# A change to a kernel

A Trainium2 kernel in raw Bass. Each change is traced through the code before it is run; then its result is given, and at the end why.

## The inputs

From the reference program:

~~~python
kernel_name = 'mk_seq_postln_d1_jaxref_r8_49c300'
~~~

The reference program's inputs, by name, type and shape:

~~~text
L0_attn_x: float32 [32, 256, 128]
L0_attn_wq: float32 [128, 128]
L0_attn_wk: float32 [128, 128]
L0_attn_wv: float32 [128, 128]
L0_attn_wo: float32 [128, 128]
L0_attn_bo: float32 [128]
L0_ffn_w1_w: float32 [512, 128]
L0_ffn_w1_s: float32 [512]
L0_ffn_w2_w: float32 [512, 128]
L0_ffn_w2_s: float32 [512]
L0_ffn_h1_w: float32 [512, 512]
L0_ffn_h1_s: float32 [512]
L0_ffn_h2_w: float32 [512, 512]
L0_ffn_h2_s: float32 [512]
L0_ffn_w3_w: float32 [128, 512]
L0_ffn_w3_s: float32 [128]
~~~

## The kernel

This version passes the check below. Parts that the changes do not touch are left out, as marked.

~~~python
from contextlib import ExitStack
import numpy as np
import concourse.bass as bass
from concourse import mybir
F32 = mybir.dt.float32
F32R = mybir.dt.float32r
BF16 = mybir.dt.bfloat16
ACT = mybir.ActivationFunctionType
ALU = mybir.AluOpType
AX_X = mybir.AxisListType.X
AX_XY = mybir.AxisListType.XY
P = 128
BATCH = 32
SEQ = 256
D = 128
HEADS = 16
DH = D // HEADS
BLK = SEQ // P
HALF = HEADS // 2
GROUP = 4
VCOLS = 32
HID = 512
KT = HID // P
CHUNK = 512
CB = CHUNK // P
CHUNKS = BATCH * SEQ // CHUNK
EPS = 1e-5
RAW_BUFS = 4
N_PIECES = 11
DMA = 16
PARTS = 3
# ... lines 32 to 41 left out
OCOLS = VCOLS // 2
SLOTS = BLK * HEADS
SPILLS = 5
XT_BUFS = 6
# ... lines 46 to 48 left out
def wait(eng, sem, value):
    if not isinstance(value, int) or value > 0:
        eng.wait_ge(sem, value)
def wait_apart(eng, sem, value, passed):
    wait(eng, sem, value)
    if not isinstance(value, int):
        eng.sem_inc(passed, 1)
AT = {"v": 1, "wo": 1, "pv 3": 4, "max 0": 6, "turn o": 6, "pv 0": 6, "turn norm": 8, "pv 1": 10, "qk": 13, "max 1": 13, "pv 2": 15}
# ... lines 57 to 67 left out
def live(index, count):
    return not isinstance(index, int) or 0 <= index < count
def a_bank(t, use):
    if (t, use) == (BATCH + 1, "wo"):
        return next(i for i in range(A_BANKS) if i not in (a_bank(BATCH, "turn o"), spare_bank()))
    return (t * len(A_USES) + A_USES.index(use)) % A_BANKS
# ... lines 74 to 89 left out
def drive(eng, step, first, loop_from, loop_to, last, unroll):
# ... lines 91 to 95 left out
    for t in range(loop_to, last + 1):
        step(t, t % unroll)
class Carried:
    def __init__(self, nc, ctx):
        def sb(name, shape, dt=F32):
            return ctx.enter_context(nc.sbuf_tensor(name, shape, dt))
        def sem(name):
            return ctx.enter_context(nc.semaphore(name))
        self.id_sb = sb("id_sb", [P, P])
        self.minus_half = sb("minus_half", [P, CB])
        self.x_in = sb("x_in", [P, CB, D])
        self.x_parts = sb("x_parts", [P, 2, CHUNK], F32R)
        self.sc = sb("sc", [P, 4, KT])
        self.sc3 = sb("sc3", [P, 1])
        self.lo_max = sb("lo_max", [P, N_PIECES])
        self.has_lo = sb("has_lo", [P, N_PIECES])
        self.flag = sb("flag", [1, 1])
        self.res = [sb(f"res{i}", [P, BLK, D]) for i in range(2)]
        self.meanvar = [sb(f"meanvar{i}", [P, BLK, 2]) for i in range(2)]
        self.vareps = sb("vareps", [P, BLK])
# ... lines 116 to 121 stand in the diff
        self.ps_b = [ctx.enter_context(nc.psum_tensor(f"ps_b{i}", [P, 512], F32)) for i in range(B_BANKS)]
        self.ps_o = ctx.enter_context(nc.psum_tensor("ps_o", [P, 512], F32))
        self.sem = sem
        self.xin_landed, self.scales_landed = sem("xin_landed"), sem("scales_landed")
        self.xT_done, self.x_hi, self.x_lo = sem("xT_done"), sem("x_hi"), sem("x_lo")
        self.flag_set, self.stats_done = sem("flag_set"), sem("stats_done")
        self.eps_done, self.rstd_done = sem("eps_done"), sem("rstd_done")
        self.x1_done, self.x1_stored = sem("x1_done"), sem("x1_stored")
def norm_x1(nc, pool, b, par, carried):
    mv = carried.meanvar[par]
    vareps, rstd = carried.vareps, carried.rstd
    wait(pool, carried.stats_done, (b + 1) * BLK)
    nc.gpsimd.tensor_scalar(vareps[:], mv[:, :, 1], EPS, None, ALU.add).then_inc(carried.eps_done, 1)
    wait(pool, carried.eps_done, b + 2)
    nc.gpsimd.tensor_tensor(rstd[:], vareps[:], carried.minus_half[:, 0:BLK], ALU.pow).then_inc(carried.rstd_done, 1)
    wait(pool, carried.rstd_done, b + 1)
    wait(pool, carried.x1_stored, (b - 1) * DMA)
    for a in range(BLK):
        ins = nc.gpsimd.tensor_scalar(carried.x1_sb[par][:, a, :], carried.res[par][:, a, :], mv[:, a, 0:1],
                                      rstd[:, a:a + 1], ALU.subtract, ALU.mult)
    ins.then_inc(carried.x1_done, 1)
def load_chunk(sp, x1_dram, c, dst, signal):
    for n in range(CHUNK // SEQ):
        sp.dma_start(dst[:, n * BLK:(n + 1) * BLK, :],
                     x1_dram.rearrange("(c n) p a d -> c p n a d", n=CHUNK // SEQ)[c, :, n, :, :]).then_inc(signal, DMA)
class Tail:
    pass
def attention(nc, block, wts, x, xT, wqT, wkT, wvT, woT, bo, qscale, ident, eye, corner, rows, x1_dram, qk_dram, raw_w, scales,
              carried):
    slope = slopes()
    with ExitStack() as ctx:
        def sb(name, shape, dt=F32):
            return ctx.enter_context(nc.sbuf_tensor(name, shape, dt))
        sem = carried.sem
        id_sb, res, meanvar, x1_sb, lo_max, has_lo = (carried.id_sb, carried.res, carried.meanvar, carried.x1_sb,
                                                      carried.lo_max, carried.has_lo)
        rows_sb = carried.x_in.rearrange("p a d -> p (a d)").rearrange("p (n t) -> p n t", n=2)
        stats_done, x1_done, x1_stored = carried.stats_done, carried.x1_done, carried.x1_stored
# ... lines 160 to 167 left out
        qk_sb = [sb(f"qk_sb{i}", [P, PARTS, 2, SEQ], BF16) for i in range(2)]
# ... lines 169 to 185 left out
        bn6 = sb("bn6", [P, BLK, 6])
        ones = sb("ones", [P, VCOLS])
        raw = sb("raw", [P, RAW_BUFS, HID])
        ps_a, ps_b = carried.ps_a, carried.ps_b
        ps_o = carried.ps_o[:].rearrange("p (n t) -> p n t", n=2)
        tail = Tail()
# ... lines 192 to 207 left out
        pv_done, o_copied = sem("pv_done"), sem("o_copied")
        o_turned, recip_done, normed = sem("o_turned"), sem("recip_done"), sem("normed")
        oT_done, oT_copied = sem("oT_done"), sem("oT_copied")
        wo_done, res_done = sem("wo_done"), sem("res_done")
        bn_done, xb_done = sem("bn_done"), sem("xb_done")
# ... lines 213 to 216 left out
        FIRST, LAST = -4, BATCH + 1
        X_BANK = spare_bank()
        pieces = []
        for (hi, lo), src in zip(wts, raw_w):
            kt, n = src.shape[1:]
            for a in range(0, kt, HID // n):
                pieces.append(tuple(w[:, a:a + HID // n, :] for w in (hi, lo, src)))
        PIECE_FIRST = 2
        piece_at = range(PIECE_FIRST, PIECE_FIRST + N_PIECES)
        assert len(pieces) == N_PIECES
        def raw_piece(n):
            width = pieces[n][2].shape[2]
            return raw[:, n % RAW_BUFS, :].rearrange("p (k n) -> p k n", n=width)
# ... lines 230 to 236 stand in the diff
        def _(sp):
            sp.dma_start(xT_sb[0][:], xT[0]).then_inc(xT_landed, DMA)
            sp.dma_start(wk_sb[:], wkT).then_inc(qk_const_landed, DMA)
            sp.dma_start(rows_sb, rows).then_inc(rows_landed, DMA)
            def spill(b, par):
                parts, terms = qk_sb[par], qk_dram[par].rearrange("n r d h t -> n (d h) r t")
                wait(sp, qk_first, b + 1)
                sp.dma_start(terms[1, :, 0:3, :],
                             parts[:, 0, 1, :].unsqueeze(1).broadcast_to([P, 3, SEQ])).then_inc(spilled, DMA)
                wait(sp, qk_second, b + 1)
                sp.dma_start(terms[1, :, 3:5, :],
                             parts[:, 1, 1, :].unsqueeze(1).broadcast_to([P, 2, SEQ])).then_inc(spilled, DMA)
                sp.dma_start(terms[0, :, 3:5, :], parts[:, 0:2, 0, :]).then_inc(spilled, DMA)
                wait(sp, qk_split, b + 1)
                sp.dma_start(terms[0, :, 0:3, :], parts[:, 0:3, 0, :]).then_inc(spilled, DMA)
                sp.dma_start(terms[:, :, 5, :].rearrange("n p t -> p n t"),
                             parts.rearrange("p r n t -> p (r n) t")[:, 0:6:5, :]).then_inc(spilled, DMA)
# ... lines 254 to 258 left out
            def max_rows(b, i, hf):
                wait(sp, m_split, b * 2 + hf + 1)
                for r in range(MPARTS):
                    dst = qk_stack[i][MROW + r:P:TILE, 0, hf * HH:(hf + 1) * HH, :]
                    sp.dma_start(dst.rearrange("g h (b q) -> g (h b) q", b=BLK),
                                 mrow[hf][:, r, :]).then_inc(m_landed[hf], DMA)
            def step(t, s):
                par = s % 2
                if live(t, BATCH):
                    max_rows(t, s, 1)
# ... lines 269 to 274 left out
                if live(t - 3, BATCH):
                    wait(sp, x1_done, t - 2)
                    wait(sp, x1_stored, (t - 3) * DMA)
                    sp.dma_start(x1_dram[t - 3], x1_sb[1 - par][:]).then_inc(x1_stored, DMA)
                if live(t, BATCH):
# ... lines 280 to 292 stand in the diff
                    wait(sp, scores_b, t * HEADS)
                    if t + 3 < STACKS:
                        sp.wait_ge(rows_laid[t + 3], 2)
                    stack(t + 3, 0)
                    if t + 3 == 0:
                        stack(0, 1)
                if t == BATCH - 1:
                    for i in range(4):
                        sp.dma_start(carried.sc[:, i, :], scales[i]).then_inc(carried.scales_landed, DMA)
                    sp.dma_start(carried.sc3[:], scales[4]).then_inc(carried.scales_landed, DMA)
                    load_chunk(sp, x1_dram, 0, carried.x_in, carried.xin_landed)
                if t == BATCH:
                    sp.wait_ge(carried.xT_done, 1)
                    load_chunk(sp, x1_dram, 1, carried.x_in, carried.xin_landed)
            for t in range(FIRST, LAST + 1):
                step(t, t % STACKS)
                if t == FIRST + 1:
# ... lines 310 to 312 left out
        def _(pe):
            def take_a(t, use):
                if (t, use) == (BATCH + 1, "wo"):
                    wait(pe, res_done, BATCH - 1)
# ... lines 317 to 385 left out
            def pv(b, par, j):
# ... lines 387 to 392 left out
                for kb in range(BLK):
                    for g in range(GROUP):
                        h = j * GROUP + g
                        first = packed(h) * VCOLS - side * OCOLS
                        mm = pe.matmul(ps_o[VCOLS * g:VCOLS * (g + 1), pack, :],
# ... lines 398 to 407 left out
            def project_v(t):
                wait(pe, xT_landed, (t + 1) * DMA)
                ps = take_b(t, "v")
                for tb in range(BLK):
                    mm = pe.matmul(ps[:, tb * D:(tb + 1) * D], xT_sb[t % XT_BUFS][:, tb * P:(tb + 1) * P],
                                   wv_sb[:], start=True, stop=True, skip_group_check=True)
                mm.then_inc(v_done, 1)
            def project_out(t):
                wait(pe, oT_copied, t - 1)
                ps = take_a(t, "wo")
                for qb in range(BLK):
                    mm = pe.matmul(ps[:, qb * D:(qb + 1) * D], oT_sb[:, qb * P:(qb + 1) * P], wo_sb[:],
# ... lines 420 to 426 left out
            def turn_o(t):
                wait(pe, o_copied, t)
                ps = take_a(t, "turn o")
                for qb in range(BLK):
                    for j in range(2):
                        mm = pe.transpose(ps[:, (qb * 2 + j) * P:(qb * 2 + j + 1) * P],
                                          o_sb[:, j, qb * P:(qb + 1) * P], id_sb[:])
                mm.then_inc(o_turned, 1)
            def turn_norm(t):
                wait(pe, normed, t)
                ps = take_b(t, "turn norm")
                for qb in range(BLK):
                    mm = pe.transpose(ps[:, qb * P:(qb + 1) * P], o_norm[:, qb, :], id_sb[:])
                mm.then_inc(oT_done, 1)
            def project_qk(t):
                wait(pe, xT_landed, (t + 5) * DMA)
                if t == FIRST:
                    pe.wait_ge(wq_scaled, 1)
                ps = take_b(t, "qk")
                for n, w in enumerate((wqs_sb, wk_sb)):
                    mm = pe.matmul(ps[:, n * SEQ:(n + 1) * SEQ], w[:], xT_sb[(t + 4) % XT_BUFS][:], start=True, stop=True,
                                   skip_group_check=True)
                mm.then_inc(qk_done, 1)
            def step(t, s):
                par = s % 2
                if t == FIRST + 2:
# ... lines 453 to 455 left out
                    pe.wait_ge(late_landed, N_LATE * DMA)
                if t == BATCH:
                    pe.wait_ge(carried.xin_landed, CHUNK // SEQ * DMA)
                    pe.wait_ge(max_done, BATCH * HEADS)
# ... lines 460 to 478 stand in the diff
                    if k == AT["pv 3"] and live(t - 1, BATCH):
                        pv(t - 1, 1 - par, 3)
                    for j in range(3):
                        if k == AT[f"pv {j}"] and live(t, BATCH):
                            pv(t, par, j)
            for t in range(FIRST, BATCH + 1):
                step(t, t % STACKS)
            tail.turn_o, tail.turn_norm, tail.project_out = turn_o, turn_norm, project_out
        @block.scalar
        def _(act):
            def copy_max(t, hf):
                wait(act, mT_done, (t + 1) * 2 + hf + 1)
                wait(act, m_split, t * 2 + hf + 1)
                nc.scalar.activation(max_f[hf][:], ps_b[b_bank(t, f"max {hf}")][0:BLK * HALF, 0:P],
                                     ACT.Copy).then_inc(m_copied, 1)
            def copy_oT(t):
                wait(act, oT_done, t)
                wait(act, wo_done, t - 1)
                nc.scalar.activation(oT_sb[:], ps_b[b_bank(t, "turn norm")][:, 0:SEQ], ACT.Copy).then_inc(oT_copied, 1)
            def lay_rows(i, n):
                nc.scalar.activation(qk_stack[i][:, n, :, :], rows_sb[:, n, :].unsqueeze(1).broadcast_to([P, HG, SEQ]),
                                     ACT.Copy).then_inc(rows_laid[i], 1)
            def step(t, s):
                par = s % 2
                if t == BATCH:
                    act.wait_ge(carried.xT_done, 1)
                    nc.scalar.activation(carried.x_parts[:, 0, :], ps_a[X_BANK][:], ACT.Copy).then_inc(carried.x_hi, 1)
                for k in range(HEADS):
                    if live(t, BATCH):
# ... lines 508 to 511 left out
                        nc.scalar.activation(probs[:, h % HALF, :], ps_b[b_bank(t, k)][:], ACT.Exp,
                                             scale=slope[h]).then_inc(exp_done, 1)
                    if k == 2 and live(t, BATCH):
# ... lines 515 to 518 left out
                        nc.scalar.activation(v_aug[par][:, :, :, 0:DH],
                                             ps_b[b_bank(t, "v")][:, 0:BLK * D].rearrange("p (a h d) -> p a h d", a=BLK, d=DH),
                                             ACT.Copy).then_inc(v_copied, 1)
                    if k == 3 and live(t - 1, BATCH):
                        wait(act, pv_done, t * 4)
                        wait(act, o_turned, t - 1)
# ... lines 525 to 530 stand in the diff
                        wait(act, qk_done, t + 5)
                        wait(act, qk_left, t + 4)
                        nc.scalar.activation(qk_f[:], ps_b[b_bank(t, "qk")][:].rearrange("p (n t) -> p n t", n=2),
                                             ACT.Copy).then_inc(qk_copied, 1)
                    if k == 14 and live(t + 1, BATCH):
                        copy_max(t, 1)
                    if t < FIRST + 3 and k == 14:
# ... lines 538 to 545 stand in the diff
                act.dma_start(dst[:], src).then_inc(const_landed, DMA)
            for t in range(FIRST, BATCH + 1):
                step(t, t % STACKS)
            tail.copy_oT = copy_oT
        @block.vector
        def _(dve):
            def lay_rows(i):
                nc.vector.tensor_copy(qk_stack[i][:, 0, :, :], rows_sb[:, 0, :].unsqueeze(1).broadcast_to([P, HG, SEQ])
                                      ).then_inc(rows_laid[i], 1)
# ... lines 555 to 558 left out
            def add_residual(t, par):
# ... lines 560 to 562 left out
                nc.vector.tensor_tensor(res[par][:].rearrange("p a d -> p (a d)"), ps_a[a_bank(t, "wo")][:, 0:BLK * D],
                                        xb_sb[par][:].rearrange("p a d -> p (a d)"), ALU.add).then_inc(res_done, 1)
            def take_stats(t, par):
                wait(dve, res_done, t - 1)
                for a in range(BLK):
                    nc.vector.bn_stats(bn6[:, a, :], res[par][:, a, :]).then_inc(bn_done, 1)
# ... lines 569 to 572 left out
            def split_first():
                parts = qk_sb[0]
# ... lines 575 to 582 left out
            def normalise(t):
                b = t - 1
                packs = ps_a[a_bank(t, "turn o")][:].rearrange("p (i c) -> p i c", c=OCOLS)
                wait(dve, o_turned, b + 1)
                nc.vector.reciprocal(recip[:], packs[:, :, DH]).then_inc(recip_done, 1)
                wait(dve, oT_done, b)
                wait(dve, recip_done, b + 1)
                nc.vector.tensor_tensor(o_norm[:].rearrange("p a (h d) -> p (a h) d", d=DH), packs[:, :, 0:DH],
                                        recip[:].unsqueeze(2).broadcast_to([P, SLOTS, DH]),
                                        ALU.mult).then_inc(normed, 1)
            def step(t, s):
                par = s % 2
# ... lines 595 to 610 left out
                            nc.vector.tensor_reduce(carried.flag[:], ps_a[a_bank(t, "wo")][0:1, SEQ:SEQ + N_PIECES], AX_X,
                                                    ALU.max).then_inc(carried.flag_set, 1)
# ... lines 613 to 638 left out
        def _(pool):
# ... lines 640 to 650 left out
            def split_piece(n):
                hi, lo, _ = pieces[n]
                pool.wait_ge(raw_landed[n % RAW_BUFS], (n // RAW_BUFS + 1) * DMA)
                nc.gpsimd.tensor_copy(hi, raw_piece(n)).then_inc(raw_hi, 1)
                pool.wait_ge(raw_hi, n + 1)
                nc.gpsimd.tensor_tensor(lo, raw_piece(n), hi.bitcast(F32), ALU.subtract).then_inc(raw_split, 1)
            def split_max(b, hf):
# ... lines 658 to 661 left out
                nc.gpsimd.tensor_tensor(mrow[hf][:, 1, :], max_f[hf][:], mrow[hf][:, 0, :], ALU.subtract).then_inc(m_split, 1)
            def split_qk(b, parts):
                wait(pool, qk_copied, b + 1)
                wait(pool, qk_split, b)
                wait(pool, spilled, (b - 1) * SPILLS * DMA)
                nc.gpsimd.tensor_copy(parts[:, 0, :, :], qk_f[:]).then_inc(qk_first, 1)
                wait(pool, qk_first, b + 1)
                nc.gpsimd.tensor_tensor(qk_rest[:], qk_f[:], parts[:, 0, :, :], ALU.subtract).then_inc(qk_left, 1)
                wait(pool, qk_left, b + 1)
                nc.gpsimd.tensor_copy(parts[:, 1, :, :], qk_rest[:]).then_inc(qk_second, 1)
                wait(pool, qk_second, b + 1)
                nc.gpsimd.tensor_tensor(parts[:, 2, :, :], qk_rest[:], parts[:, 1, :, :], ALU.subtract).then_inc(qk_split, 1)
            def step(t, s):
                par = s % 2
                if t + 1 in piece_at:
# ... lines 677 to 686 stand in the diff
                    if t == 1:
                        pool.wait_ge(late_landed, N_LATE * DMA)
                    wait(pool, x_landed, t * DMA)
                    wait(pool, res_done, t - 3)
                    nc.gpsimd.tensor_tensor(xb_sb[1 - par][:], x_sb[1 - par][:], bo_b, ALU.add).then_inc(xb_done, 1)
                if live(t - 2, BATCH - 1):
                    norm_x1(nc, pool, t - 2, par, carried)
                if t in piece_at:
                    split_piece(t - PIECE_FIRST)
            for t in range(FIRST, LAST + 1):
                step(t, t % STACKS)
    return tail
def ffn(nc, block, wts, x1_dram, out, carried, tail):
    (w1h, w1l), (w2h, w2l), (h1h, h1l), (h2h, h2l), (w3h, w3l) = wts
    with ExitStack() as ctx:
        def sb(name, shape, dt=F32):
            return ctx.enter_context(nc.sbuf_tensor(name, shape, dt))
        sem = carried.sem
# ... lines 705 to 714 stand in the diff
        meanvar = sb("meanvar_f", [P, CB, 2])
        vareps = sb("vareps_f", [P, CB])
        rstd = sb("rstd_f", [P, CB])
        y_out = sb("y_out", [P, CB, D])
        ps_r, ps_s, ps_x, ps_y = tail.ps_r, tail.ps_s, tail.ps_x, tail.ps_y
        passed = {e: sem(f"passed2_{e}") for e in ("sp", "dve", "pool")}
# ... lines 721 to 727 stand in the diff
        eps_done, rstd_done, out_done = sem("eps2_done"), sem("rstd2_done"), sem("out_done")
        STEPS = dict(first=-1, loop_from=3, loop_to=CHUNKS - 3, last=CHUNKS, unroll=1)
        def tokens(dram, c):
            return dram[c].rearrange("a p d -> p a d")
        out_c = out.rearrange("(c n) (a p) d -> c p n a d", n=CHUNK // SEQ, p=P)
        NB = CHUNK // SEQ
        @block.sync
        def _(sp):
            def step(c, s):
                if live(c - 1, CHUNKS):
                    wait_apart(sp, res_done, c - 1, passed["sp"])
                    load_chunk(sp, x1_dram, c - 1, x_res, xres_landed)
                if live(c - 2, CHUNKS):
                    wait_apart(sp, out_done, c - 1, passed["sp"])
                    for n in range(NB):
                        sp.dma_start(out_c[c - 2, :, n, :, :], y_out[:, n * BLK:(n + 1) * BLK, :]).then_inc(out_stored, DMA)
                if live(c + 3, CHUNKS):
                    wait_apart(sp, xT_done, c + 3, passed["sp"])
                    load_chunk(sp, x1_dram, c + 3, x_in, xin_landed)
                if isinstance(c, int) and c == 0:
                    sp.wait_ge(carried.x1_done, BATCH)
                    sp.dma_start(x1_dram[BATCH - 1], carried.x1_sb[(BATCH - 1) % 2][:]).then_inc(carried.x1_stored, DMA)
# ... lines 750 to 757 stand in the diff
        def _(pe):
            def product_part(ps, o, wh, wl, ah, al, kt, k):
                w_hi = wh[:, k, o * P:(o + 1) * P]
                a_hi, a_lo = (ah[:, k, :], al[:, k, :]) if kt > 1 else (ah, al)
                pe.matmul(ps[:], w_hi, a_hi, start=(k == 0), stop=False)
                if wl is not None:
                    pe.matmul(ps[:], wl[:, k, o * P:(o + 1) * P], a_hi, start=False, stop=False)
                return pe.matmul(ps[:], w_hi, a_lo, start=False, stop=(k == kt - 1))
            def product(ps, o, wh, wl, ah, al, kt, ready=None):
                for k in range(kt):
                    if ready is not None:
# ... lines 769 to 783 stand in the diff
                        ready = (lambda k: wait(pe, g1_lo, c * KT + k + 1)) if o == 0 else None
                        product(ps_r[o], o, h1h, lows["h1"], g1h, g1l, KT, ready).then_inc(l2_done, 1)
                if live(c - 1, CHUNKS):
                    if isinstance(c, int) and c == 1:
                        pe.wait_ge(tail.res_done, BATCH)
                    wait(pe, res_done, c - 1)
                    product(ps_y, 0, w3h, lows["w3"], g3h, g3l, KT,
                            lambda k: wait(pe, g3_lo, (c - 1) * KT + k + 1)).then_inc(l4_done, 1)
                if live(c + 1, CHUNKS):
# ... lines 793 to 801 stand in the diff
                        product(ps_s[o % 2], o, w1h, lows["w1"], xh, xl, 1).then_inc(silu_in, 1)
# ... lines 803 to 825 stand in the diff
                    for o in range(KT):
                        if live(c + 1, CHUNKS):
                            wait(pe, gate_done, (c + 1) * KT + o + 1)
                        else:
                            wait(pe, gelu2_done, c * KT + o + 1)
                        ready = (lambda k: wait(pe, g2_lo, c * KT + k + 1)) if o == 0 else None
                        product(ps_r[o], o, h2h, lows["h2"], g2h, g2l, KT, ready).then_inc(l3_done, 1)
            pe.wait_ge(carried.flag_set, 1)
            any_lo = pe.value_load(carried.flag[:].bitcast(mybir.dt.int32))
            weight_lows = {"w1": w1l, "w2": w2l, "h1": h1l, "h2": h2l, "w3": w3l}
# ... lines 836 to 840 left out
        def _(act):
            def gelus(c, layer, in_done, out_hi, prev_use, prev_lo, done):
                for o in range(KT):
                    wait(act, in_done, c * KT + o + 1)
# ... lines 845 to 853 stand in the diff
                if live(c, CHUNKS):
                    gelus(c, 0, l2_done, g2h, (l3_done, c * KT), (g3_lo, (c - 1) * KT), gelu2_done)
                for o in range(KT):
                    if live(c + 1, CHUNKS):
                        wait(act, silu_in, (c + 1) * KT + o + 1)
                        wait(act, gate_done, c * KT + o + 1)
                        nc.scalar.activation(act_f[:, o, :], ps_s[o % 2][:], ACT.Silu,
                                             scale=sc[:, 0, o:o + 1]).then_inc(silu_done, 1)
                    if o == 1 and isinstance(c, int) and c == -1:
                        tail.copy_oT(BATCH)
# ... lines 864 to 874 stand in the diff
                    nc.scalar.activation(xh, ps_x[:], ACT.Copy).then_inc(x_hi, 1)
                if live(c, CHUNKS):
                    gelus(c, 1, l3_done, g3h, (l4_done, c), (g2_lo, c * KT), gelu3_done)
            act.wait_ge(carried.scales_landed, 5 * DMA)
# ... lines 879 to 887 stand in the diff
                wait(dve, rstd_done, c + 1)
                wait(dve, out_stored, c * NB * DMA)
                wait_apart(dve, stats_done, (c + 1) * CB, passed["dve"])
                for a in range(CB):
# ... lines 892 to 904 stand in the diff
                        wait(dve, up_in, n)
                        wait(dve, g1_lo, c * KT + o + 1)
# ... lines 907 to 916 stand in the diff
                            wait(dve, g1_hi, n)
                            nc.vector.tensor_tensor(g1l[:, i - 1, :], gate_f[:, i - 1, :], g1h[:, i - 1, :].bitcast(F32),
                                                    ALU.subtract).then_inc(g1_lo, 1)
                    if first:
                        par = (BATCH + 1) % 2
                        tail.add_residual(BATCH + 1, par)
                        tail.take_stats(BATCH + 1, par)
                        tail.sum_stats(BATCH + 1, par)
# ... lines 925 to 953 stand in the diff
                    wait(pool, eps_done, c)
                    nc.gpsimd.tensor_tensor(rstd[:], vareps[:], minus_half[:], ALU.pow).then_inc(rstd_done, 1)
            drive(pool, step, **STEPS)
def build(nc, a, out):
    x1_dram = nc.dram_tensor("x1_scratch", [BATCH, P, BLK, D], F32, kind="Internal").ap()
    qk_dram = nc.dram_tensor("qk_scratch", [2, 2, TERMS, DH, HEADS, SEQ], BF16, kind="Internal").ap()
    with ExitStack() as ctx:
        wts = []
        for name, kt, n in (("w1", 1, HID), ("w2", 1, HID), ("h1", KT, HID), ("h2", KT, HID), ("w3", KT, D)):
            wts.append(tuple(ctx.enter_context(nc.sbuf_tensor(f"{name}_{part}", [P, kt, n], F32R)) for part in ("hi", "lo")))
        scales = [a[n] for n in ("w1_s", "w2_s", "h1_s", "h2_s", "w3_s")]
        carried = Carried(nc, ctx)
        raw_w = [a[n].rearrange("(k p) n -> p k n", p=P) for n in ("w1T", "w2T", "h1T", "h2T", "w3T")]
        block = ctx.enter_context(nc.Block())
        tail = attention(nc, block, wts, a["x"], a["xT"], a["wqT"], a["wkT"], a["wvT"], a["woT"], a["bo"], a["qscale"], a["ident"],
                  a["eye"], a["corner"], a["rows"], x1_dram, qk_dram, raw_w, scales, carried)
        ffn(nc, block, wts, x1_dram, out, carried, tail)
def bias_rows():
    pos = np.arange(SEQ, dtype=np.float32)
    sub = np.arange(SEQ) // TILE
    first = (sub < 2).astype(np.float32)
    second = 1.0 - first
# ... lines 976 to 1026 left out
~~~

## The check

Each version is built for the chip and then run in the instruction-level simulator with its race detector on. The run must end, and the outputs must be finite and agree with the reference within bounds. A version can fail by a data race, a semaphore race, a deadlock, NaN or inf, wrong values, a read of memory that it has not written, or a refusal by the build. The simulator fills memory that was never written with NaN and refuses most reads of bytes that still belong to an earlier tile.

## Change 1, to the kernel above

~~~diff
--- before.py
+++ after.py
@@ -116,6 +116,7 @@
         self.rstd = sb("rstd", [P, BLK])
         self.x1_sb = [sb(f"x1_sb{i}", [P, BLK, D]) for i in range(2)]
         self.act_f, self.gate_f = sb("act_f", [P, KT, CHUNK]), sb("gate_f", [P, KT, CHUNK])
+        self.gelu_f = sb("gelu_f", [P, KT, CHUNK])
         self.g1h, self.g1l = sb("g1h", [P, KT, CHUNK], F32R), sb("g1l", [P, KT, CHUNK], F32R)
         self.x_res = sb("x_res", [P, CB, D])
         self.ps_a = [ctx.enter_context(nc.psum_tensor(f"ps_a{i}", [P, 512], F32)) for i in range(A_BANKS)]
@@ -230,7 +231,7 @@
         N_CONST, N_QK_CONST, N_LATE = 3, 3, 3
         FLAG_AT = PIECE_FIRST + N_PIECES + 2
         tail.o_copied, tail.exp_done, tail.oT_copied, tail.normed, tail.res_done = o_copied, exp_done, oT_copied, normed, res_done
-        tail.ps_s, tail.ps_x, tail.ps_y = (carried.ps_o, ps_a[X_BANK]), ps_a[a_bank(BATCH, "turn o")], ps_a[a_bank(BATCH + 1, "wo")]
+        tail.ps_s, tail.ps_x, tail.ps_y = (ps_a[X_BANK], carried.ps_o), ps_a[a_bank(BATCH, "turn o")], ps_a[a_bank(BATCH + 1, "wo")]
         last_norm = b_bank(BATCH, "turn norm")
         tail.ps_r = [ps_b[(last_norm + 1 + o) % B_BANKS] for o in range(KT)]
         @block.sync
@@ -280,13 +281,11 @@
                     wait(sp, xb_done, t - 1)
                     wait(sp, x_landed, t * DMA)
                     sp.dma_start(x_sb[par][:], x[t].rearrange("(a p) d -> p a d", p=P)).then_inc(x_landed, DMA)
-                if t == -1:
-                    max_rows(0, 0, 0)
                 if live(t + 3, BATCH):
                     for half in range(2):
                         wait(sp, stacked[1 - par][half], (t + 3) // 2 * GROUPS * DMA)
                     spill(t + 3, 1 - par)
-                if live(t + 1, BATCH) and t >= 0:
+                if live(t + 1, BATCH) and t >= -1:
                     max_rows(t + 1, (s + 1) % STACKS, 0)
                 if live(t + 3, BATCH):
                     wait(sp, spilled, (t + 4) * SPILLS * DMA)
@@ -460,19 +459,21 @@
                     for a in range(CB):
                         mm = pe.transpose(ps_a[X_BANK][:, a * P:(a + 1) * P], carried.x_in[:, a, :], id_sb[:])
                     mm.then_inc(carried.xT_done, 1)
+                if t == FIRST + 2:
+                    project_qk(t)
                 for k in range(HEADS):
                     scores(t, s, k)
                     if k == AT["wo"] and live(t - 2, BATCH):
                         project_out(t)
                     if k == AT["v"] and live(t, BATCH):
                         project_v(t)
-                    if k == (3 if t < 0 else AT["max 0"]) and live(t + 1, BATCH):
+                    if k == (5 if t < 0 else AT["max 0"]) and live(t + 1, BATCH):
                         turn_max(t, 0)
                     if k == AT["turn o"] and live(t - 1, BATCH - 1):
                         turn_o(t)
                     if k == AT["turn norm"] and live(t - 1, BATCH - 1):
                         turn_norm(t)
-                    if k == AT["qk"] and live(t + 4, BATCH):
+                    if k == (8 if t < 0 else AT["qk"]) and live(t + 4, BATCH) and t != FIRST + 2:
                         project_qk(t)
                     if k == AT["max 1"] and live(t + 1, BATCH):
                         turn_max(t, 1)
@@ -525,6 +526,9 @@
                         nc.scalar.activation(o_sb[:], ps_o[:], ACT.Copy).then_inc(o_copied, 1)
                     if k == 3 and live(t + 1, BATCH):
                         copy_max(t, 0)
+                        if t == -1:
+                            lay_rows(3, 0)
+                            lay_rows(3, 1)
                     if k == 9 and live(t - 1, BATCH - 1):
                         copy_oT(t)
                     if k == 13 and live(t + 4, BATCH):
@@ -538,8 +542,7 @@
                         act.wait_ge(rows_landed, DMA)
                         lay_rows(t - FIRST, 1)
                         if t == FIRST + 2:
-                            for i, n in ((2, 0), (3, 0), (3, 1)):
-                                lay_rows(i, n)
+                            lay_rows(2, 0)
             for dst, src in ((wq_sb, wqT), (qscale_sb, qscale)):
                 act.dma_start(dst[:], src).then_inc(qk_const_landed, DMA)
             for dst, src in ((eye_f, eye), (corner_f, corner), (id_sb, ident)):
@@ -677,10 +680,10 @@
                     load_piece(t + 1 - PIECE_FIRST)
                 if live(t, BATCH):
                     split_max(t, 1)
+                if live(t + 3, BATCH) and t + 3 > 0:
+                    split_qk(t + 3, qk_sb[1 - par])
                 if t == -1:
                     split_max(0, 0)
-                if live(t + 3, BATCH) and t + 3 > 0:
-                    split_qk(t + 3, qk_sb[1 - par])
                 if live(t + 1, BATCH) and t >= 0:
                     split_max(t + 1, 0)
                 if live(t - 1, BATCH):
@@ -705,10 +708,10 @@
         id_sb, minus_half, sc, sc3, x_in = carried.id_sb, carried.minus_half, carried.sc, carried.sc3, carried.x_in
         xh, xl = (carried.x_parts[:, i, :] for i in range(2))
         xin_landed, xT_done, x_hi, x_lo = carried.xin_landed, carried.xT_done, carried.x_hi, carried.x_lo
-        x_res, act_f, gate_f, g1h, g1l = carried.x_res, carried.act_f, carried.gate_f, carried.g1h, carried.g1l
+        x_res, act_f, gate_f, gelu_f, g1h, g1l = (carried.x_res, carried.act_f, carried.gate_f, carried.gelu_f, carried.g1h,
+                                                   carried.g1l)
         g2h, g2l = sb("g2h", [P, KT, CHUNK], F32R), sb("g2l", [P, KT, CHUNK], F32R)
         g3h, g3l = sb("g3h", [P, KT, CHUNK], F32R), sb("g3l", [P, KT, CHUNK], F32R)
-        gelu_f = sb("gelu_f", [P, KT, CHUNK])
         y_sb = sb("y_sb", [P, CHUNK])
         res = sb("res_f", [P, CB, D])
         bn6 = sb("bn6_f", [P, CB, 6])
@@ -721,7 +724,7 @@
         xres_landed, out_stored = sem("xres_landed"), sem("out_stored")
         silu_in, up_in, silu_done, gate_done = sem("silu_in"), sem("up_in"), sem("silu_done"), sem("gate_done")
         g1_hi, g1_lo = sem("g1_hi"), sem("g1_lo")
-        l2_done, gelu2_done, g2_lo = sem("l2_done"), sem("gelu2_done"), sem("g2_lo")
+        l2_done, gelu2_done, g2_hi, g2_lo = sem("l2_done"), sem("gelu2_done"), sem("g2_hi"), sem("g2_lo")
         l3_done, gelu3_done, g3_lo = sem("l3_done"), sem("gelu3_done"), sem("g3_lo")
         l4_done, y_copied, y_turned = sem("l4_done"), sem("y_copied"), sem("y_turned")
         res_done, bn_done, stats_done = sem("res2_done"), sem("bn2_done"), sem("stats2_done")
@@ -750,8 +753,8 @@
                 if isinstance(c, int) and c == 1:
                     sp.wait_ge(carried.x1_stored, BATCH * DMA)
             drive(sp, step, **STEPS)
-            sp.wait_ge(out_done, CHUNKS)
             for n in range(NB):
+                sp.wait_ge(out_done, CHUNKS + n)
                 sp.dma_start(out_c[CHUNKS - 1, :, n, :, :], y_out[:, n * BLK:(n + 1) * BLK, :]).then_inc(out_stored, DMA)
             sp.wait_ge(out_stored, CHUNKS * NB * DMA)
         @block.tensor
@@ -769,15 +772,24 @@
                         ready(k)
                     mm = product_part(ps, o, wh, wl, ah, al, kt, k)
                 return mm
+            def turn_x(c):
+                wait(pe, xin_landed, (c + 3) * NB * DMA)
+                wait(pe, x_lo, c + 2)
+                if isinstance(c, int) and c == -1:
+                    pe.wait_ge(tail.normed, BATCH)
+                for a in range(CB):
+                    mm = pe.transpose(ps_x[:, a * P:(a + 1) * P], x_in[:, a, :], id_sb[:])
+                mm.then_inc(xT_done, 1)
             def step(c, s, lows):
                 if isinstance(c, int) and c == 0:
-                    wait(pe, gate_done, KT)
-                    for k in range(KT):
-                        wait(pe, g1_lo, k + 1)
-                        for o in range(KT):
-                            mm = product_part(ps_r[o], o, h1h, lows["h1"], g1h, g1l, KT, k)
-                            if k == KT - 1:
-                                mm.then_inc(l2_done, 1)
+                    for pair in range(0, KT, 2):
+                        wait(pe, gate_done, pair + 2)
+                        for k in range(KT):
+                            wait(pe, g1_lo, k + 1)
+                            for o in (pair, pair + 1):
+                                mm = product_part(ps_r[o], o, h1h, lows["h1"], g1h, g1l, KT, k)
+                                if k == KT - 1:
+                                    mm.then_inc(l2_done, 1)
                 elif live(c, CHUNKS):
                     for o in range(KT):
                         wait(pe, gelu3_done, (c - 1) * KT + o + 1)
@@ -793,9 +805,10 @@
                     wait(pe, x_lo, c + 2)
                     first = isinstance(c, int) and c == -1
                     if first:
-                        pe.wait_ge(tail.o_copied, BATCH)
                         pe.wait_ge(tail.exp_done, BATCH * HEADS)
                     for o in range(KT):
+                        if first and o == 1:
+                            pe.wait_ge(tail.o_copied, BATCH)
                         if first and o == KT - 1:
                             pe.wait_ge(tail.oT_copied, BATCH)
                         wait(pe, silu_done, (c + 1) * KT + o - 1)
@@ -803,23 +816,22 @@
                         if live(c, CHUNKS):
                             wait(pe, gelu2_done, c * KT + o + 1)
                         product(ps_r[o], o, w2h, lows["w2"], xh, xl, 1).then_inc(up_in, 1)
+                        if isinstance(c, int) and c == 0 and o == 1:
+                            turn_x(c)
                         if first and o == 0:
                             tail.turn_o(BATCH)
                         if first and o == 1:
                             tail.turn_norm(BATCH)
                         if first and o == 2:
                             tail.project_out(BATCH + 1)
-                if live(c + 2, CHUNKS):
-                    wait(pe, xin_landed, (c + 3) * NB * DMA)
-                    wait(pe, x_lo, c + 2)
-                    if isinstance(c, int) and c == -1:
-                        pe.wait_ge(tail.normed, BATCH)
-                    for a in range(CB):
-                        mm = pe.transpose(ps_x[:, a * P:(a + 1) * P], x_in[:, a, :], id_sb[:])
-                    mm.then_inc(xT_done, 1)
+                if live(c + 2, CHUNKS) and not (isinstance(c, int) and c == 0):
+                    turn_x(c)
                 if live(c - 1, CHUNKS):
                     wait(pe, y_copied, c)
                     for a in range(CB):
+                        if a == BLK and isinstance(c, int) and c == CHUNKS:
+                            mm.then_inc(y_turned, 1)
+                            pe.wait_ge(y_copied, CHUNKS + 1)
                         mm = pe.transpose(ps_y[:, a * P:(a + 1) * P], y_sb[:, a * P:(a + 1) * P], id_sb[:])
                     mm.then_inc(y_turned, 1)
                 if live(c, CHUNKS):
@@ -845,9 +857,10 @@
                     wait(act, prev_lo[0], prev_lo[1] + o + 1)
                     if o == 0 and prev_use is not None:
                         wait(act, *prev_use)
-                    if layer == 0 and o == 0 and isinstance(c, int) and c == 0:
-                        act.wait_ge(carried.stats_done, BATCH * BLK)
                     scale = sc[:, 2 + layer, o:o + 1]
+                    if layer == 0 and isinstance(c, int) and c == 0:
+                        nc.scalar.activation(gelu_f[:, o, :], ps_r[o][:], ACT.Gelu, scale=scale).then_inc(done, 1)
+                        continue
                     nc.scalar.activation(gelu_f[:, o, :], ps_r[o][:], ACT.Gelu, scale=scale)
                     nc.scalar.activation(out_hi[:, o, :], ps_r[o][:], ACT.Gelu, scale=scale).then_inc(done, 1)
             def step(c, s):
@@ -864,11 +877,14 @@
                     if o == 1 and live(c - 1, CHUNKS):
                         wait(act, l4_done, c)
                         wait(act, y_turned, c - 1)
-                        nc.scalar.activation(y_sb[:], ps_y[:], ACT.Copy, scale=sc3[:, 0:1]).then_inc(y_copied, 1)
-                if isinstance(c, int) and c == -1:
-                    for o in range(KT):
-                        act.wait_ge(gate_done, o + 1)
-                        nc.scalar.activation(g1h[:, o, :], gate_f[:, o, :], ACT.Copy).then_inc(g1_hi, 1)
+                        parts = NB if isinstance(c, int) and c == CHUNKS else 1
+                        for n in range(parts):
+                            cols = slice(n * CHUNK // parts, (n + 1) * CHUNK // parts)
+                            nc.scalar.activation(y_sb[:, cols], ps_y[:, cols], ACT.Copy, scale=sc3[:, 0:1]).then_inc(y_copied, 1)
+                    if isinstance(c, int) and c == -1 and o >= 2:
+                        for i in (o * 2 - 4, o * 2 - 3):
+                            act.wait_ge(gate_done, i + 1)
+                            nc.scalar.activation(g1h[:, i, :], gate_f[:, i, :], ACT.Copy).then_inc(g1_hi, 1)
                 if live(c + 2, CHUNKS):
                     wait(act, xT_done, c + 3)
                     wait(act, up_in, (c + 2) * KT)
@@ -879,9 +895,14 @@
             drive(act, step, **STEPS)
         @block.vector
         def _(dve):
-            def lows(c, hi, lo, done, signal):
+            def lows(c, hi, lo, done, signal, cast=False, meanwhile=None):
                 for o in range(KT):
+                    if o == KT - 1 and meanwhile is not None:
+                        meanwhile()
                     wait(dve, done, c * KT + o + 1)
+                    if cast:
+                        nc.vector.tensor_copy(hi[:, o, :], gelu_f[:, o, :]).then_inc(g2_hi, 1)
+                        dve.wait_ge(g2_hi, o + 1)
                     nc.vector.tensor_tensor(lo[:, o, :], gelu_f[:, o, :], hi[:, o, :].bitcast(F32),
                                             ALU.subtract).then_inc(signal, 1)
             def normalise(c):
@@ -892,13 +913,41 @@
                     ins = nc.vector.tensor_scalar(y_out[:, a, :], res[:, a, :], meanvar[:, a, 0:1],
                                                   rstd[:, a:a + 1], ALU.subtract, ALU.mult)
                 ins.then_inc(out_done, 1)
+            def stats(c):
+                wait(dve, res_done, c)
+                for a in range(CB):
+                    nc.vector.bn_stats(bn6[:, a, :], res[:, a, :]).then_inc(bn_done, 1)
+                wait_apart(dve, bn_done, c * CB, passed["dve"])
+                for a in range(CB):
+                    nc.vector.bn_aggr(meanvar[:, a, :], bn6[:, a, :]).then_inc(stats_done, 1)
+            def finish(n):
+                c, blocks, cols = CHUNKS - 1, range(n * BLK, (n + 1) * BLK), slice(n * BLK * D, (n + 1) * BLK * D)
+                part = slice(n * BLK, (n + 1) * BLK)
+                dve.wait_ge(y_turned, c + n + 1)
+                dve.wait_ge(xres_landed, CHUNKS * NB * DMA)
+                dve.wait_ge(out_done, c)
+                nc.vector.tensor_tensor(res[:].rearrange("p a d -> p (a d)")[:, cols], ps_y[:, cols],
+                                        x_res[:].rearrange("p a d -> p (a d)")[:, cols], ALU.add).then_inc(res_done, 1)
+                dve.wait_ge(res_done, c + n + 1)
+                for a in blocks:
+                    nc.vector.bn_stats(bn6[:, a, :], res[:, a, :]).then_inc(bn_done, 1)
+                dve.wait_ge(bn_done, c * CB + (n + 1) * BLK)
+                for a in blocks:
+                    nc.vector.bn_aggr(meanvar[:, a, :], bn6[:, a, :]).then_inc(stats_done, 1)
+                dve.wait_ge(rstd_done, c + n + 1)
+                dve.wait_ge(out_stored, c * NB * DMA)
+                for a in blocks:
+                    ins = nc.vector.tensor_scalar(y_out[:, a, :], res[:, a, :], meanvar[:, a, 0:1],
+                                                  rstd[:, a:a + 1], ALU.subtract, ALU.mult)
+                ins.then_inc(out_done, 1)
             def step(c, s):
                 if live(c, CHUNKS):
-                    lows(c, g2h, g2l, gelu2_done, g2_lo)
-                if live(c - 2, CHUNKS):
+                    lows(c, g2h, g2l, gelu2_done, g2_lo, isinstance(c, int) and c == 0)
+                if live(c - 2, CHUNKS) and not (isinstance(c, int) and c == CHUNKS):
                     normalise(c - 2)
                 if live(c + 1, CHUNKS):
                     wait(dve, l2_done, (c + 1) * KT)
+                    first = isinstance(c, int) and c == -1
                     for o in range(KT):
                         n = (c + 1) * KT + o + 1
                         wait(dve, silu_done, n)
@@ -907,10 +956,14 @@
                         nc.vector.scalar_tensor_tensor(out=gate_f[:, o, :], in0=ps_r[o][:], scalar=sc[:, 1, o:o + 1],
                                                        in1=act_f[:, o, :], op0=ALU.mult,
                                                        op1=ALU.mult).then_inc(gate_done, 1)
-                    first = isinstance(c, int) and c == -1
-                    for i in range(KT + 1):
+                        if first and o >= 2:
+                            for i in (o * 2 - 4, o * 2 - 3):
+                                dve.wait_ge(g1_hi, i + 1)
+                                nc.vector.tensor_tensor(g1l[:, i, :], gate_f[:, i, :], g1h[:, i, :].bitcast(F32),
+                                                        ALU.subtract).then_inc(g1_lo, 1)
+                    for i in range(0 if first else KT + 1):
                         n = (c + 1) * KT + i
-                        if i < KT and not first:
+                        if i < KT:
                             wait(dve, gate_done, n + 1)
                             nc.vector.tensor_copy(g1h[:, i, :], gate_f[:, i, :]).then_inc(g1_hi, 1)
                         if i > 0:
@@ -925,29 +978,38 @@
                 if live(c + 2, CHUNKS):
                     wait(dve, x_hi, c + 3)
                     nc.vector.tensor_tensor(xl, ps_x[:], xh.bitcast(F32), ALU.subtract).then_inc(x_lo, 1)
-                if live(c - 1, CHUNKS):
+                if isinstance(c, int) and c == CHUNKS:
+                    for n in range(NB):
+                        finish(n)
+                elif live(c - 1, CHUNKS):
                     wait(dve, y_turned, c)
                     wait(dve, xres_landed, c * NB * DMA)
                     wait(dve, out_done, c - 1)
                     nc.vector.tensor_tensor(res[:].rearrange("p a d -> p (a d)"), ps_y[:],
                                             x_res[:].rearrange("p a d -> p (a d)"), ALU.add).then_inc(res_done, 1)
+                last = isinstance(c, int) and c == CHUNKS - 1
+                if last:
+                    stats(c)
                 if live(c, CHUNKS):
-                    lows(c, g3h, g3l, gelu3_done, g3_lo)
-                if live(c - 1, CHUNKS):
-                    wait(dve, res_done, c)
-                    for a in range(CB):
-                        nc.vector.bn_stats(bn6[:, a, :], res[:, a, :]).then_inc(bn_done, 1)
-                    wait_apart(dve, bn_done, c * CB, passed["dve"])
-                    for a in range(CB):
-                        nc.vector.bn_aggr(meanvar[:, a, :], bn6[:, a, :]).then_inc(stats_done, 1)
+                    lows(c, g3h, g3l, gelu3_done, g3_lo, meanwhile=(lambda: normalise(c - 1)) if last else None)
+                if live(c - 1, CHUNKS) and not last and not (isinstance(c, int) and c == CHUNKS):
+                    stats(c)
             dve.wait_ge(carried.scales_landed, 5 * DMA)
             drive(dve, step, **STEPS)
-            normalise(CHUNKS - 1)
         @block.gpsimd
         def _(pool):
             norm_x1(nc, pool, BATCH - 1, (BATCH - 1) % 2, carried)
             def step(c, s):
-                if live(c - 1, CHUNKS):
+                if isinstance(c, int) and c == CHUNKS:
+                    for n in range(NB):
+                        part = slice(n * BLK, (n + 1) * BLK)
+                        pool.wait_ge(out_done, c - 1)
+                        pool.wait_ge(stats_done, (c - 1) * CB + (n + 1) * BLK)
+                        nc.gpsimd.tensor_scalar(vareps[:, part], meanvar[:, part, 1], EPS, None, ALU.add).then_inc(eps_done, 1)
+                        pool.wait_ge(eps_done, c + n)
+                        nc.gpsimd.tensor_tensor(rstd[:, part], vareps[:, part], minus_half[:, part],
+                                                ALU.pow).then_inc(rstd_done, 1)
+                elif live(c - 1, CHUNKS):
                     wait(pool, out_done, c - 1)
                     wait_apart(pool, stats_done, c * CB, passed["pool"])
                     nc.gpsimd.tensor_scalar(vareps[:], meanvar[:, :, 1], EPS, None, ALU.add).then_inc(eps_done, 1)
~~~

### Trace

1. Hunks in order:
- `gelu_f` (KT·CHUNK·4 = 8192 B per partition) moves from the ffn stack to `Carried`.
- `tail.ps_s` swaps its two banks.
- SP at t = -1 runs `max_rows(0, 0, 0)` after `spill(2)`.
- PE at t < 0 moves `turn_max` 0 to k = 5 and `project_qk` to k = 8, or ahead of the k loop at t = -2.
- ACT lays `qk_stack[3]` at t = -1, k = 3.
- Pool splits qk before max at t = -1.
- `g2_hi` is new.
- The final store on SP is per half.
- `turn_x` is factored out and moved earlier at c = 0. The c = 0 layer 2 runs in pairs, and the `o_copied` wait moves to o = 1.
- PE at c = 16 splits the `ps_y` transposes.
- ACT's layer 0 gelus at c = 0 write only `gelu_f`, and the `stats_done` wait goes. `y_sb` is copied in halves at c = 16, and `g1h` is interleaved at c = -1.
- DVE gains cast `lows`, `stats`, `finish` and an interleaved `g1l`.
- Pool works in halves at c = 16.

2. Space: the carried area grows by 8 KiB during attention. The attention allocations are partly left out, so no total can be formed.

3. Prologue: can SP, Pool and ACT block each other at t = -1? SP's `spill(2)` needs `qk_split` 3. Pool now supplies that before `split_max(0, 0)`, from `qk_copied` 3, which ACT issues at t = -2, k = 13. SP then waits `m_split` 1. Slot index: s = 3, and (3+1)%4 = 0, the same slot as before. No cycle appears. The bodies of `turn_max` and `take_b` are left out. The printed order of max 0, qk, max 1 is kept at t = -1, and t = -2 has no max turn.

4. Rows of slot 3: SP waits `rows_laid[3]` for 2 before `stack(3, 0)` at t = 0, and ACT gives both increments at t = -1. Slot 2 gets `lay_rows(2, 1)` and `lay_rows(2, 0)` at t = -2, before SP's wait at t = -1.

5. Swapped `ps_s`: the first silu product now writes `ps_a[X_BANK]`. Its last readers made `x_hi` and `x_lo`, and `wait(pe, x_lo, c + 2)` asks for 1. The product at o = 1 writes `ps_o` after `o_copied` reaches 32. The `ps_r` banks are covered by `exp_done`, and the last one by `oT_copied`.

6. Interleaving at c = -1: ACT does silu 0, silu 1, `copy_oT`, silu 2, then waits `gate_done` 1 and 2 and writes `g1h` 0 and 1. DVE, after gate 2, waits `g1_hi` 1 and 2. At o = 3 the indices are 2 and 3, and gate 3 precedes the DVE wait. PE's o = 3 product needs `oT_copied`, already issued by ACT at o = 1. There is no circle.

7. Pairs at c = 0: `gate_done` 2 frees `ps_r[0..1]`, and 4 frees `ps_r[2..3]`. Each open group has its own bank, so `start` clears nothing of its partner. `l2_done` rises in order 1, 2, 3, 4.

8. Gelu at c = 0: DVE copies `gelu_f` to `g2h`, waits `g2_hi` o + 1, subtracts, then raises `g2_lo`. PE reads after `g2_lo`. ACT's next write of `gelu_f` waits `g2_lo` o + 1.
The removed `stats_done` wait guarded attention bytes under `g2h`. DVE is now the writer. It has already passed `res_done` in `take_stats`, which covers PE's `oT_sb` and the residual inputs. What remains is `bn6`. `qk_sb` alone takes 6 KiB ahead of it, and the other sizes are left out. VectorE is strict FIFO on this queue, though the Trainium skill's VectorE page warns that this does not make a same-engine read-after-write safe. Here the pair is an old read and a later write, which matters only if `bn6` lies under `g2h`. No fault is shown.

9. `turn_x(0)` after o = 1: `x_lo` 2 means both readers of `ps_x` are done. `xin_landed` for 3 chunks comes from SP's step -1, whose `xT_done` 2 comes from `turn_x(-1)`. ACT overwrites `xh` only after `up_in` 8. This holds.

10. Counts at the end, c = 16. Pool: `eps_done` stands at 15, and the halves give 16 and 17, matching `c + n`. DVE `finish(0)` waits `y_turned` 16, `xres_landed` 32·16, `out_done` 15, `bn_done` 62, `rstd_done` 16 and `out_stored` 30·16. `out_done` 15 comes from `normalise(14)` in the c = 15 `meanwhile`. SP stores chunk 14 in step 16 and reaches 30·16. The final stores wait 16 and 17. No deadlock.

11. Bank use at c = 16. ACT runs two instructions: `y_sb[:, 0:256]` from `ps_y[:, 0:256]` (`y_copied` 16), then `y_sb[:, 256:512]` from `ps_y[:, 256:512]` (`y_copied` 17). PE has `wait(pe, y_copied, c)`, which passes at 16, and transposes a = 0, 1 into `ps_y[:, 0:256]`. Is the second ACT read ordered with these writes? `ps_y` is one [P, 512] F32 tensor, 2048 B, exactly one bank, over all four quadrants. `pe.wait_ge(y_copied, CHUNKS + 1)` comes only at a == 2. So PE writes the bank while ScalarE may still read its other half. Columns are disjoint, but the Trainium skill's PSUM page states that two engines in one bank and quadrant collide even at disjoint columns.

12. The same bank again: `y_turned` 16 releases DVE's `finish(0)`, which reads `ps_y[:, 0:256]`. PE, needing only `y_copied` 17, writes `ps_y[:, 256:512]` with a = 2, 3. No wait on PE refers to `res_done` 16. This is a second unordered pair. Before the change, one `y_copied` and one `y_turned` covered the whole bank.

13. Weighing: the other counts close on their lines, and the byte ranges inside `ps_y` never overlap, so values would agree if only bytes mattered. By bank, PE against ACT comes first, since ACT's second copy starts just as `y_copied` 16 releases PE. PE against DVE follows. The forecast is a PSUM bank conflict in the last chunk, with some chance that only byte overlap is checked.

Verdict before the run: it fails with a data race (chance of passing: 32 in 100).

### Result

The version failed with a data race.

~~~text
PsumBankConflict: PSUM bank conflict (core 0): PE WRITE(ps_a1) and the earlier Activation READ(ps_a1) both use PSUM bank 1, partitions 0-31, and nothing orders them: the earlier instruction is Activation instruction #1068 and engine PE is only synchronized with Activation instructions through #1067.
Prior Instruction I-17576 : ACT Activation out=[dt.float32@y_sb_set+256:[[512, 128], [1, 256]]] in=[dt.float32@ps_a1_set+256:[[512, 128], [1, 256]], 0, dt.float32@sc3_set:[[1, 128], [1, 1]], 0] func=ActivationFunctionType.Copy  update:S[y_copied]++1
Current Instruction I-15887 :  PE Matmult wait:S[y_copied]>=16 out=[dt.float32@ps_a1_set:[[512, 128], [1, 128]]] in=[dt.float32@id_sb_set:[[128, 128], [1, 128]], dt.float32@y_sb_set:[[512, 128], [1, 128]]] start_tensor_calc=True stop_tensor_calc=True is_transpose=True tile_size=(128, 128) tile_position=(0, 0) 
~~~

## Trying a fix

Steps 11 and 12 found it: `ps_a1` is `ps_y`, Activation #1068 its second half copy, I-15887 the a = 0 transpose released by `y_copied` 16. PE needs separate banks for both turned halves; `ps_s` is idle then, and keeps the overlap that waits would remove.

~~~diff
--- before.py
+++ after.py
@@ -833,5 +833,6 @@
                             mm.then_inc(y_turned, 1)
                             pe.wait_ge(y_copied, CHUNKS + 1)
-                        mm = pe.transpose(ps_y[:, a * P:(a + 1) * P], y_sb[:, a * P:(a + 1) * P], id_sb[:])
+                        turned = ps_s[a // BLK] if isinstance(c, int) and c == CHUNKS else ps_y
+                        mm = pe.transpose(turned[:, a * P:(a + 1) * P], y_sb[:, a * P:(a + 1) * P], id_sb[:])
                     mm.then_inc(y_turned, 1)
                 if live(c, CHUNKS):
@@ -927,5 +928,5 @@
                 dve.wait_ge(xres_landed, CHUNKS * NB * DMA)
                 dve.wait_ge(out_done, c)
-                nc.vector.tensor_tensor(res[:].rearrange("p a d -> p (a d)")[:, cols], ps_y[:, cols],
+                nc.vector.tensor_tensor(res[:].rearrange("p a d -> p (a d)")[:, cols], ps_s[n][:, cols],
                                         x_res[:].rearrange("p a d -> p (a d)")[:, cols], ALU.add).then_inc(res_done, 1)
                 dve.wait_ge(res_done, c + n + 1)
~~~

ACT reads `ps_y`, PE writes `ps_s[0]` and then `ps_s[1]`, and DVE reads each after its own `y_turned`. The last Silu reads precede `gate_done` 64, which PE awaited at c = 14. No allocation or count changes, and both operations use the same columns. The risk is a second fault in the last chunk's split statistics or stores, but their printed counts close. Chance of passing: 88 in 100.

The patched version passed the check.

The pass confirms that the bank conflict is gone and that no second fault followed in the simulator; the patched version was not run on a chip. The patch cures the fault without a new wait and gives up nothing of the change. "PE needs separate banks for both turned halves" is too strong: one for half 0 suffices, since half 1 waits `y_copied` 17 and could stay in `ps_y`, whose ACT reads are over by then.

## Why change 1 failed

The rule comes from the PSUM page and the message: two engines in one bank and quadrant must be ordered, even at disjoint columns. Before the change, a single `y_copied` count covered ACT's whole read of `ps_y`, and a single `y_turned` count covered all of PE's transposes into it.

On a chip the result could be wrong if the accesses overlap: the PSUM page gives wrong data for the colliding read and status 1004. That was not run.

The trace in hindsight. The forecast was right. Step 11 decided it, with the exact pair. The result settles the doubt in step 13: the checker orders accesses by bank, not only by bytes.

Step 12's second pair, DVE's `finish(0)` read against PE's a = 2, 3 writes, follows from the code but was not reported, since the run stopped earlier. The patched version lacks it, because the two halves use different banks. Steps 2, 3 and 8 leaned on left-out lines. The patched version keeps those parts, so its pass settles them, the ordering in steps 3 and 8 for the simulator only.

To carry over. When a copy out of a PSUM bank, or a write into it, is split into parts with a semaphore count each, check every other engine's wait against the last part that touches the same bank and quadrant, or give the parts separate banks that are already free.
